# A change to a kernel

A Trainium2 kernel in raw Bass. Each change is traced through the code before it is run; then its result is given, and at the end why.

## The inputs

The reference program's inputs, by name, type and shape:

~~~text
x: float32 [16, 256, 256]
ctx_1024: float32 [16, 256, 256]
L0_xattn_gamma_media: float32 [256]
L0_xattn_beta_media: float32 [256]
L0_xattn_gamma_lat: float32 [256]
L0_xattn_beta_lat: float32 [256]
L0_xattn_Wq: float32 [256, 1024]
L0_xattn_bq: float32 [1024]
L0_xattn_Wkv: float32 [256, 2048]
L0_xattn_bkv: float32 [2048]
L0_xattn_Wo: float32 [1024, 256]
L0_xattn_bo: float32 [256]
L0_ffn_W1: float32 [1024, 256]
L0_ffn_b1: float32 [1024]
L0_ffn_W2: float32 [256, 1024]
L0_ffn_b2: float32 [256]
L0_ffn_scale: float32 []
L1_xattn_Wq_w: float32 [256, 256]
L1_xattn_Wq_b: float32 [256]
L1_xattn_Wk_w: float32 [256, 256]
L1_xattn_Wk_b: float32 [256]
L1_xattn_Wv_w: float32 [256, 256]
L1_xattn_Wv_b: float32 [256]
L1_ffn_Wg: float32 [8, 256, 256]
L1_ffn_Wu: float32 [8, 256, 256]
L1_ffn_Wd: float32 [8, 256, 256]
L1_ffn_Wr: float32 [256, 8]
L1_ffn_temperature: float32 [1]
~~~

## The kernel

This version passes the check below. Parts that the changes do not touch are left out, as marked.

~~~python
import concourse.bass as bass
from concourse import mybir
from contextlib import ExitStack
from dataclasses import dataclass
from typing import Any, Callable
F32 = mybir.dt.float32
F32R = mybir.dt.float32r
ACT = mybir.ActivationFunctionType
ALU = mybir.AluOpType
AX = mybir.AxisListType
P = 128
B = 16
S = 256
# ... lines 14 to 64 left out
    def __init__(self, names, first, before=None, step=0, turn=None):
        self.names, self.first, self.before = names, first, before
# ... lines 67 to 78 left out
def latent_attention(nc, ctx, mem, x, ctx_in, x1, g_media, b_media, g_lat, b_lat, Wq, bq, Wkv, bkv, Wo, bo):
# ... lines 80 to 87 left out
    def slot(h, prev, nxt):
# ... lines 89 to 95 left out
        if h < KT:
            out.append(("V", KT + h))
        if h >= H - 2:
            out += [("V", 2 * (h - H + 2)), ("V", 2 * (h - H + 2) + 1)]
        return out + [("T", h, 0), ("T", h, 1)]
    def last_slot(h):
        out = [("K", h + 2)] if h + 2 < H else []
        if h == 0:
            out += [("Q", 1), ("O", H - 1)] + [("V", KT + j) for j in range(KT)]
# ... lines 105 to 113 left out
    opening = [("V", 0), ("V", 1), ("K", 0), ("Q", 0), ("K", 1), ("V", 2), ("V", 3)]
# ... lines 115 to 183 left out
    def is_ahead(b):
        return isinstance(b, int) and b == B - 2
# ... lines 186 to 188 left out
    def weight_part(part):
        n = int(part[1])
        tiles = {"V": (raw_v, wvh, wvl), "K": (raw_k, wkh, wkl), "Q": (raw_q, wqh, wql), "O": (raw_o, woh, wol)}[part[0]]
# ... lines 192 to 197 left out
    def sync(sp, other):
        def load(part):
# ... lines 200 to 202 left out
            else:
                w = {"V": Wkv[:, INNER:], "K": Wkv[:, 0:INNER], "Q": Wq}[part[0]]
# ... lines 205 to 289 left out
    def scalar(act, other):
# ... lines 291 to 310 left out
        def high_half(order, i):
# ... lines 312 to 323 left out
            elif name[0] == "V":
# ... lines 325 to 336 left out
        for i in range(len(opening)):
# ... lines 338 to 340 left out
            if opening[i] == ("V", 2):
# ... lines 342 to 372 left out
    def vector(dve, other):
# ... lines 374 to 421 left out
        def low_half(order, i):
# ... lines 423 to 435 left out
            elif name[0] == "V":
# ... lines 437 to 517 left out
    def tensor(pe, other):
# ... lines 519 to 533 left out
        def scores(b, h, order, i):
            pe.wait_ge(ring_lo, order.done(("K", h), i))
            pe.wait_ge(ring_lo, order.done(("Q", h // 2), i))
            for t in range(ST):
                if not (isinstance(b, int) and b == 0 and h == 0):
# ... lines 539 to 542 left out
        def fill(order, i, b):
# ... lines 544 to 557 left out
            elif name[0] == "V":
# ... lines 559 to 584 left out
        for i in range(len(opening)):
            pe.wait_ge(kv_ready, 1 if opening[i] in (("V", 0), ("V", 1)) else 2)
# ... lines 587 to 590 left out
        def turn(order, b, prev, nxt):
            i = 0
            for h in range(H):
# ... lines 594 to 600 left out
                for j, name in enumerate(names):
                    if not prev and (h, name) in ((0, ("V", KT)), (2, ("K", 4)), (2, ("Q", 2))):
# ... lines 603 to 632 left out
def ffn_attention_experts(nc, ctx, mem, first, x1, z, ctxT, out, W1T, b1, W2T, b2, scale, Wq, bq, Wk, bk, WvT, bv, Wg, Wu,
                          Wd, Wr, temp):
    HID = W1T.shape[2]
    HC = HID // P
    E = Wg.shape[0]
# ... lines 638 to 643 left out
    BANK = {("H", 0): 0, ("H", 1): 1, ("H", 2): 2, ("H", 3): 3, "Y0": 0, "Y1": 1, "V": 2, "B": 0,
# ... lines 645 to 666 left out
    wr_two, wr_raw = put("low", "wr_two", [P, DC, 2, E], F32R), put("low", "wr_raw", [P, DC, E])
    index = put("low", "index", [P, E])
# ... lines 669 to 679 left out
    HROW = S + 16
    hh, hl = (put("w_values", n, [P, HC, HROW], F32R, odd=0) for n in ("hh", "hl"))
    Q, V, PT = (slice(n, n + 3, 2) for n in (1, 4, 5))
# ... lines 683 to 688 left out
    once = {"K": (wk_raw, mh, ml), "Q": (wq_raw, cth, ctl), "V": (wv_raw, wvh, wvl)}
# ... lines 690 to 696 left out
    sig, dist, near, wz, fb, top, mask, wts = (
        put("values0", n, [P, ST, E]) for n in ("sig", "dist", "near", "wz", "fb", "top", "mask", "wts"))
    top_at = put("values0", "top_at", [P, ST, E], mybir.dt.uint32)
# ... lines 700 to 703 left out
    for e in range(E):
# ... lines 705 to 712 left out
    OWN = {("H", 0): ps_c, ("H", 1): ps_x, ("H", 2): ps_c, ("H", 3): ps_x, "Y0": ps_c, "Y1": ps_x, "A": ps_c,
           "M": ps_c, "UV": ps_x, "B": ps_x, "V": ps_c, "Q": ps_x, "S": ps_c, "T": ps_x, "O": ps_x}
    def bank(n, name):
        return OWN[name] if isinstance(n, int) and n == 0 and name in OWN else ring[BANK[name]]
    small_in = sem("small_in")
    w1_in, w2_in, wqkv_in = sem("w1_in"), sem("w2_in"), sem("wqkv_in")
    expert_in = [sem(f"expert_in{e}") for e in range(E)]
# ... lines 720 to 729 left out
    def of_each(what, names):
        return {n: sem(f"{what}_{n if isinstance(n, str) else n[0] + str(n[1])}") for n in names}
# ... lines 732 to 741 left out
    gate_full, up_full, silu_done, he_ready, he_hi, he_lo, down_full, acc_ready = (
        sem(n) for n in ("gate_full", "up_full", "silu_done", "he_ready", "he_hi", "he_lo", "down_full", "acc_ready"))
# ... lines 744 to 782 left out
    def sync(sp):
# ... lines 784 to 788 left out
        def rows_spread(n):
# ... lines 790 to 795 left out
            if not (isinstance(n, int) and n == 0):
# ... lines 797 to 817 left out
        def beside(h, done):
# ... lines 819 to 823 left out
            if done == "input":
# ... lines 825 to 827 left out
                for name, w in (("K", Wk), ("Q", Wq), ("V", WvT)):
# ... lines 829 to 834 left out
                sp.wait_ge(first.sems["sim_full"], B * E * ST)
# ... lines 836 to 843 left out
                for e in range(5, E):
                    experts_in(e)
        def rest():
            sp.sem_inc(out_done, 16)
            def turn(t, chain, more, more2, warm):
                if more2:
                    rows_load(t + 2)
                if more:
# ... lines 852 to 855 left out
                if more2:
                    rows_spread(t + 2)
                take(acc_ready, t * E + 2)
# ... lines 859 to 862 left out
    def gpsimd(pool):
# ... lines 864 to 894 left out
        def weight_low(n, w, q):
            take(w_hi[w], n * 4 + q + 1)
            raw, high, low = (w_piece(w, q, tile) for tile in W[w])
            nc.gpsimd.tensor_tensor(low, raw, f32(high), ALU.subtract).then_inc(w_lo[w], 1)
# ... lines 899 to 904 left out
        def early(h):
            if h == 4:
                for e in range(E):
# ... lines 908 to 913 left out
        def ahead(h):
# ... lines 915 to 932 left out
            if h == 7:
                weight_low(0, "1", 0)
                weight_low(0, "1", 1)
        def beside(h, done):
            if (h, done) == (0, "begin"):
                rstd_of(0, "A")
            if (h, done) == (0, "probs"):
                weight_low(0, "1", 2)
                weight_low(0, "1", 3)
            if (h, done) == (1, "probs"):
                for q in range(4):
                    weight_low(0, "2", q)
            if (h, done) == (2, "probs"):
                odd_scaled(1)
            if (h, done) == (3, "probs"):
# ... lines 948 to 951 left out
                nc.gpsimd.tensor_copy(wr[:, :, 0:2 * E].rearrange("p c (z e) -> p c z e", z=2), f32(wr_two[:]))\
# ... lines 953 to 972 left out
            if (h, done) == (7, "probs"):
                rstd_of(0, "C")
                for q in range(4):
                    weight_low(1, "1", q)
        def rest():
            def turn(t, chain, more, more2, warm):
                if more:
# ... lines 980 to 984 left out
                if more:
# ... lines 986 to 990 left out
                if more:
                    rstd_of(t + 1, "A")
                    if more2:
# ... lines 994 to 999 left out
    def scalar(act):
# ... lines 1001 to 1029 left out
        def context_high(t):
            act.wait_ge(ct_in, t * 16 + 16)
            raw = gel[0].rearrange("p (c s) -> p c s", c=DC) if isinstance(t, int) and t == 0 else ct_raw[:]
            nc.scalar.activation(cth[:], raw, ACT.Copy).then_inc(ct_hi, 1)
        def silu(i, e):
            act.wait_ge(gate_full, i * E + e + 1)
            nc.scalar.activation(act_e[:, e % 2, :], ps_g[:], ACT.Silu).then_inc(silu_done, 1)
        def hidden_high(i, e):
            act.wait_ge(he_ready, i * E + e + 1)
            nc.scalar.activation(heh[:, e % 2].rearrange("p c s -> p (c s)"), act_e[:, e % 2, :], ACT.Copy)\
                .then_inc(he_hi, 1)
        def gelu_high(t, n):
# ... lines 1042 to 1050 left out
            nc.scalar.activation(hh[:, 2 * n:2 * n + 2, 0:S], gel[n % 2].rearrange("p (c s) -> p c s", c=2),
# ... lines 1052 to 1055 left out
        def queries_high(t):
            act.wait_ge(full["Q"], t + 1)
            cd = halves(bank(t, "Q"))
            for k in range(DC):
                last = nc.scalar.activation(hh[:, Q.start + 2 * k, 0:S], cd[:, k, :], ACT.Identity,
# ... lines 1061 to 1069 left out
        def c_high(t):
            act.wait_ge(up_full, t * E)
# ... lines 1072 to 1095 left out
        def beside(h, done):
            if (h, done) == (0, ("V", 5)):
# ... lines 1098 to 1111 left out
            if (h, done) == (3, ("T", 3, 1)):
                attention_weight_high("Q")
                attention_weight_high("V")
# ... lines 1115 to 1119 left out
            if (h, done) == (4, ("T", 4, 1)):
                copy_high(0, "V", hh[:, V, 0:S])
# ... lines 1122 to 1126 left out
            if (h, done) == (6, ("O", 5)):
                copy_high(0, "T", hh[:, PT, 0:S])
# ... lines 1129 to 1147 left out
        def rest():
            def turn(t, chain, more, more2, warm):
# ... lines 1150 to 1170 left out
                if more:
# ... lines 1172 to 1175 left out
                if chain:
                    copy_high(t, "V", hh[:, V, 0:S])
                experts(3)
                if more:
# ... lines 1180 to 1182 left out
                if more:
# ... lines 1184 to 1189 left out
                if more:
# ... lines 1191 to 1196 left out
                if more:
                    weight_high(t + 1, "1", 0)
                    weight_high(t + 1, "1", 1)
                if chain:
                    copy_high(t, "T", hh[:, PT, 0:S])
                silu(i, 6)
                hidden_high(i, 6)
                if more:
# ... lines 1205 to 1209 left out
                if more:
# ... lines 1211 to 1213 left out
                if more:
# ... lines 1215 to 1217 left out
                if more2:
# ... lines 1219 to 1222 left out
                if more:
# ... lines 1224 to 1229 left out
    def vector(dve):
# ... lines 1231 to 1241 left out
        def norm_apply(n, w, src):
            dve.wait_ge(rstd_ready[w], n + 1)
            for k in range(ST):
                last = nc.vector.tensor_scalar(ln[:, k, :], src[:, k, :], mv[:, k, 0:1], rstd[:, k:k + 1],
                                               ALU.subtract, ALU.mult)
            last.then_inc(ln_ready[w], 1)
        def rows_stats(n):
            dve.wait_ge(rows_in, n * 16 + 16)
            nc.vector.bn_stats(row_stats[:], first_rows[:]).then_inc(row_step, 1)
            take(row_step, n * 2 + 1)
            nc.vector.bn_aggr(row_mv[:], row_stats[:]).then_inc(row_step, 1)
        def rows_apply(n):
            dve.wait_ge(row_rstd_step, n * 2 + 2)
            nc.vector.tensor_scalar(first_rows[:], first_rows[:], row_mv[:, 0:1], row_rstd[:], ALU.subtract, ALU.mult)\
                .then_inc(rows_ready, 1)
        def weight_low(n, w, q):
            dve.wait_ge(w_hi[w], n * 4 + q + 1)
            raw, high, low = (w_piece(w, q, tile) for tile in W[w])
            nc.vector.tensor_tensor(low, raw, f32(high), ALU.subtract).then_inc(w_lo[w], 1)
        def attention_weight_low(name, done):
            dve.wait_ge(wqkv_hi, done)
            raw, high, low = once[name]
            nc.vector.tensor_tensor(low[:], raw[:], f32(high[:]), ALU.subtract).then_inc(wqkv_lo, 1)
        def folded_biases():
            dve.wait_ge(m_full, 1)
            nc.vector.tensor_scalar(v_b[:], OWN["UV"][:, 0:D], QSCALE, None, ALU.mult)
            nc.vector.tensor_reduce(sums[:], OWN["UV"][:, D:D + 6].rearrange("p (n z) -> p n z", z=2), AX.X, ALU.add)\
                .then_inc(uv_step, 1)
            dve.wait_ge(uv_step, 1)
            nc.vector.tensor_scalar(shift[:], sums[:, 0:1], QSCALE, None, ALU.mult)
            nc.vector.tensor_scalar(sums[:, 1:3], sums[:, 1:3], QSCALE, None, ALU.mult).then_inc(uv_step, 1)
        def folded_low():
            dve.wait_ge(wqkv_hi, 4)
            nc.vector.scalar_tensor_tensor(ml[:], halves(OWN["M"]), QSCALE, f32(mh[:]), ALU.mult, ALU.subtract)\
                .then_inc(wqkv_lo, 1)
        def expert_low(e, j):
            dve.wait_ge(warm_hi, 3 * e + j + 1)
            if e > 1:
                dve.wait_ge(warm_lo, 3 * e + j)
            raw, dh, dl = expert_piece(e, j)
            nc.vector.tensor_tensor(dl, raw, f32(dh), ALU.subtract).then_inc(warm_lo, 1)
        def context_low(t):
            dve.wait_ge(ct_hi, t + 1)
            raw = gel[0].rearrange("p (c s) -> p c s", c=DC) if isinstance(t, int) and t == 0 else ct_raw[:]
            nc.vector.tensor_tensor(ctl[:], raw, f32(cth[:]), ALU.subtract).then_inc(ct_lo, 1)
        def hidden(i, e):
            dve.wait_ge(silu_done, i * E + e + 1)
            dve.wait_ge(up_full, i * E + e + 1)
            nc.vector.tensor_tensor(act_e[:, e % 2, :], act_e[:, e % 2, :], ps_u[:], ALU.mult).then_inc(he_ready, 1)
        def hidden_low(i, e):
            dve.wait_ge(he_hi, i * E + e + 1)
            nc.vector.tensor_tensor(hel[:, e % 2].rearrange("p c s -> p (c s)"), act_e[:, e % 2, :],
                                    f32(heh[:, e % 2]).rearrange("p c s -> p (c s)"), ALU.subtract)\
                .then_inc(he_lo, 1)
        def weigh(i, e):
            dve.wait_ge(down_full, i * E + e + 1)
            if e == 0:
                dve.wait_ge(wts_ready, i + 1)
                dve.wait_ge(out_done, i * 16 + 16)
            else:
                dve.wait_ge(acc_ready, i * E + e + 2)
            for k in range(ST):
                last = nc.vector.scalar_tensor_tensor(acc[:, k, :], ps_d[e % 2][:, k * D:(k + 1) * D],
                                                      wts[:, k, e:e + 1], (x3_s if e == 0 else acc)[:, k, :],
                                                      ALU.mult, ALU.add)
            last.then_inc(acc_ready, 1)
        def gelu_low(t, n):
            dve.wait_ge(hi["H", n], t + 1)
            nc.vector.tensor_tensor(hl[:, 2 * n:2 * n + 2, 0:S], gel[n % 2].rearrange("p (c s) -> p c s", c=2),
                                    f32(hh[:, 2 * n:2 * n + 2, 0:S]), ALU.subtract).then_inc(lo["H", n], 1)
        def copy_low(n, name, dl, dh):
            dve.wait_ge(hi[name], n + 1)
            nc.vector.tensor_tensor(dl, halves(bank(n, name)), f32(dh), ALU.subtract).then_inc(lo[name], 1)
        def queries_low(t):
            dve.wait_ge(hi["Q"], t + 1)
            cd = halves(bank(t, "Q"))
            for k in range(DC):
                last = nc.vector.scalar_tensor_tensor(hl[:, Q.start + 2 * k, 0:S], cd[:, k, :], sums[:, 1 + k:2 + k],
                                                      f32(hh[:, Q.start + 2 * k, 0:S]), ALU.add, ALU.subtract)
            last.then_inc(lo["Q"], 1)
        def second_residual(t):
            dve.wait_ge(y_full, t * ST + ST)
            dve.wait_ge(x1_biased, t + 1)
            if not (isinstance(t, int) and t == 0):
                dve.wait_ge(acc_ready, (t - 1) * E + 3)
            for k in range(ST):
                last = nc.vector.tensor_tensor(x2_s[:, k, :], bank(t, f"Y{k}")[:, 0:D], x1_s[:, k, :], ALU.add)
            last.then_inc(x2_ready, 1)
            dve.wait_ge(x2_ready, t + 1)
        def bias_x1(n):
            dve.wait_ge(ln_ready["A"], n + 1)
            nc.vector.tensor_tensor(x1_s[:], x1_s[:], b2_b[:].unsqueeze(1).to_broadcast([P, ST, D]), ALU.add)\
                .then_inc(x1_biased, 1)
        def bias_x2(n):
            dve.wait_ge(ln_ready["B"], n + 1)
            nc.vector.tensor_tensor(x2_s[:], x2_s[:], bv_b[:].unsqueeze(1).to_broadcast([P, ST, D]), ALU.add)\
                .then_inc(x2_biased, 1)
        def row_shifts(n):
            dve.wait_ge(ln_ready["B"], n + 1)
            for k in range(ST):
                last = nc.vector.scalar_tensor_tensor(pr[:, k, :], ln[:, k, :], 1.0, v_b[:], ALU.mult, ALU.mult,
                                                      accum_out=row_sum[:, k:k + 1])
            last.then_inc(shift_in, 1)
            take(shift_in, n + 1)
            nc.vector.tensor_scalar(row_shift[:], row_sum[:], shift[:, 0:1], None, ALU.add).then_inc(shift_ready, 1)
        def maxima(t):
            dve.wait_ge(full["S"], t + 1)
            nc.vector.tensor_reduce(nmax[:], halves(bank(t, "S")), AX.X, ALU.max, negate=True)\
                .then_inc(max_ready, 1)
            dve.wait_ge(max_ready, 2 * t + 1)
            dve.wait_ge(shift_ready, t + 1)
            for k in range(ST):
                last = nc.vector.scalar_tensor_tensor(peak[:, k:k + 1], nmax[:, k:k + 1], row_shift[:, k:k + 1],
                                                      row_shift[:, k:k + 1], ALU.subtract, ALU.add)
            last.then_inc(max_ready, 1)
        def inverses(t):
            dve.wait_ge(hi["S"], t + 1)
            nc.vector.reciprocal(rinv[:], rsum[:]).then_inc(lo["S"], 1)
        def third_residual(t):
            dve.wait_ge(full["O"], t + 1)
            dve.wait_ge(x2_biased, t + 1)
            dve.wait_ge(lo["S"], t + 1)
            cd = halves(bank(t, "O"))
            for k in range(ST):
                last = nc.vector.scalar_tensor_tensor(x3_s[:, k, :], cd[:, k, :], rinv[:, k:k + 1], x2_s[:, k, :],
                                                      ALU.mult, ALU.add)
            last.then_inc(lo["O"], 1)
            dve.wait_ge(lo["O"], t + 1)
        def scores_sum(t):
            dve.wait_ge(full["R"], 2 * t + 2)
            nc.vector.tensor_reduce(dist[:], ring[BANK["R"]][:, S:2 * S].rearrange("p (t m) -> p t m", t=ST)[:, :, 0:2 * E]
                                    .rearrange("p t (z e) -> p t e z", z=2), AX.X, ALU.add)\
                .then_inc(lo["R"], 1)
        ROUTE = 14
        def distances(t):
            dve.wait_ge(hi["R"], 2 * t + 2)
            nc.vector.tensor_scalar(sig[:], sig[:], 0.5, 0.5, ALU.mult, ALU.add).then_inc(sig_ready, 1)
            dve.wait_ge(sig_ready, t + 1)
            nc.vector.tensor_scalar(dist[:], sig[:], GOLDEN_CENTER, None, ALU.subtract)
            nc.vector.tensor_scalar(near[:], sig[:], GOLDEN_LOWER, None, ALU.is_ge).then_inc(route_step, 1)
            dve.wait_ge(route_step, t * (ROUTE + 1) + 1)
            nc.vector.scalar_tensor_tensor(near[:], sig[:], GOLDEN_UPPER, near[:], ALU.is_le, ALU.mult)
            nc.vector.scalar_tensor_tensor(dist[:], dist[:], -1.0, dist[:], ALU.mult, ALU.max)\
                .then_inc(dist_ready, 1)
        def routing(i, part):
            v = nc.vector
            tiles = range(ST)
            def wide(a):
                return a[:].unsqueeze(2).to_broadcast([P, ST, E])
            stages = [
                [lambda: v.tensor_tensor(wz[:], wz[:], near[:], ALU.mult)] +
                [lambda k=k: v.max(top[:, k, :], fb[:, k, :]) for k in tiles],
                [lambda: v.reduce_sum(wsum[:], wz[:], AX.X)] +
                [lambda k=k: v.max_index(top_at[:, k, :], top[:, k, :], fb[:, k, :]) for k in tiles],
                [lambda: v.tensor_scalar(none_in[:], wsum[:], 1e-8, None, ALU.is_lt),
                 lambda: v.tensor_copy(top_f[:], top_at[:, :, 0:2])],
                [lambda: v.tensor_scalar(some_in[:], none_in[:], -1.0, 1.0, ALU.mult, ALU.add)] +
                [lambda k=k: v.tensor_scalar(mask[:, k, :], index[:], top_f[:, k, 0:1], None, ALU.is_equal)
                 for k in tiles],
                [lambda k=k: v.scalar_tensor_tensor(mask[:, k, :], index[:], top_f[:, k, 1:2],
                                                    mask[:, k, :], ALU.is_equal, ALU.add) for k in tiles],
                [lambda: v.tensor_tensor(fb[:], fb[:], mask[:], ALU.mult),
                 lambda: v.tensor_tensor(wz[:], wz[:], wide(some_in), ALU.mult)],
                [lambda: v.reduce_sum(fsum[:], fb[:], AX.X)],
                [lambda: v.tensor_scalar(fsum[:], fsum[:], 1e-8, None, ALU.max)],
                [lambda: v.reciprocal(fsum[:], fsum[:])],
                [lambda: v.tensor_tensor(fsum[:], fsum[:], none_in[:], ALU.mult)],
                [lambda k=k: v.scalar_tensor_tensor(wz[:, k, :], fb[:, k, :], fsum[:, k:k + 1], wz[:, k, :],
# ... lines 1410 to 1436 left out
        def ahead(h):
            if h == 1:
                rows_stats(0)
            if h == 2:
                rows_apply(0)
            if h == 4:
                rows_stats(1)
            if h == 6:
                rows_apply(1)
        def beside(h, done):
            if (h, done) == (0, "begin"):
                dve.sem_inc(acc_ready, 2)
                dve.wait_ge(x1_in, 16)
                norm_stats(0, "A", x1_s)
            if (h, done) == (0, ("K", 2)):
                norm_apply(0, "A", x1_s)
            if (h, done) == (0, ("V", 5)):
                copy_low(0, "A", xtl[:], xth[:])
            if (h, done) == (1, ("K", 3)):
                gelu_low(0, 0)
            if (h, done) == (1, ("O", 0)):
                gelu_low(0, 1)
            if (h, done) == (1, ("T", 1, 1)):
                gelu_low(0, 2)
            if (h, done) == (2, ("K", 4)):
                gelu_low(0, 3)
                bias_x1(0)
            if (h, done) == (3, "maxima"):
                attention_weight_low("K", 1)
            if (h, done) == (3, ("T", 3, 1)):
                attention_weight_low("Q", 2)
                attention_weight_low("V", 3)
            if (h, done) == (4, "begin"):
                second_residual(0)
                norm_stats(0, "B", x2_s)
            if (h, done) == (4, ("K", 6)):
                norm_apply(0, "B", x2_s)
                folded_biases()
                folded_low()
                context_low(0)
            if (h, done) == (4, ("O", 3)):
                dve.wait_ge(x1_in, 32)
                norm_stats(1, "A", x1_s)
                copy_low(0, "B", xtl[:], xth[:])
                row_shifts(0)
            if (h, done) == (4, ("T", 4, 1)):
                norm_apply(1, "A", x1_s)
                copy_low(0, "V", hl[:, V, 0:S], hh[:, V, 0:S])
                bias_x2(0)
            if (h, done) == (5, "maxima"):
                queries_low(0)
            if (h, done) == (5, ("T", 5, 1)):
                maxima(0)
                rows_stats(2)
            if (h, done) == (6, "maxima"):
                inverses(0)
            if (h, done) == (6, ("O", 5)):
                copy_low(0, "T", hl[:, PT, 0:S], hh[:, PT, 0:S])
            if (h, done) == (6, ("T", 6, 1)):
                copy_low(1, "A", xtl[:], xth[:])
                rows_apply(2)
            if (h, done) == (7, ("T", 7, 1)):
                third_residual(0)
                norm_stats(0, "C", x3_s)
                for j in range(2):
                    expert_low(0, j)
            if (h, done) == (8, ("O", 7)):
                norm_apply(0, "C", x3_s)
                expert_low(0, 2)
            if (h, done) == (8, "residual"):
                copy_low(0, "C", xcl[:], xch[:])
                for j in range(3):
                    expert_low(1, j)
                hidden(0, 0)
                scores_sum(0)
                hidden_low(0, 0)
                distances(0)
                for q in range(4):
                    weight_low(1, "2", q)
        def rest():
            def turn(t, chain, more, more2, warm):
# ... lines 1518 to 1527 stand in the diff
                routing(i, 0)
                hidden(i, 2)
                routing(i, 1)
                if chain:
                    context_low(t)
                hidden_low(i, 2)
                routing(i, 2)
# ... lines 1535 to 1555 stand in the diff
                if more:
                    dve.wait_ge(x1_in, t * 16 + 32)
                    norm_stats(t + 1, "A", x1_s)
                hidden(i, 4)
                if chain:
                    bias_x2(t)
                hidden_low(i, 4)
# ... lines 1563 to 1568 stand in the diff
                    maxima(t)
                if warm:
                    for j in range(3):
                        expert_low(6, j)
                hidden(i, 5)
                hidden_low(i, 5)
                if chain:
                    inverses(t)
                weigh(i, 4)
                if chain:
                    copy_low(t, "T", hl[:, PT, 0:S], hh[:, PT, 0:S])
                if warm:
                    for j in range(3):
                        expert_low(7, j)
                if more and not warm:
                    weight_low(t + 1, "1", 0)
                hidden(i, 6)
                if chain:
                    third_residual(t)
                    norm_stats(t, "C", x3_s)
                if more:
                    copy_low(t + 1, "A", xtl[:], xth[:])
                weigh(i, 5)
                if chain:
                    norm_apply(t, "C", x3_s)
                hidden_low(i, 6)
                hidden(i, 7)
                if more:
                    weight_low(t + 1, "1", 0 if warm else 1)
                hidden_low(i, 7)
                if chain:
                    copy_low(t, "C", xcl[:], xch[:])
                if more and warm:
                    weight_low(t + 1, "1", 1)
                if more2:
                    rows_apply(t + 2)
                weigh(i, 6)
                weigh(i, 7)
                if more:
                    weight_low(t + 1, "1", 2)
                if chain:
                    hidden(t, 0)
                    scores_sum(t)
                if more:
                    weight_low(t + 1, "1", 3)
# ... lines 1614 to 1622 stand in the diff
        def product(out, parts, left_h, left_l, right_h, right_l):
            for n, part in enumerate(parts):
                lh, ll, rh, rl = left_h(part), left_l(part), right_h(part), right_l(part)
                nc.tensor.matmul(out, lh, rh, start=(n == 0), stop=False)
                nc.tensor.matmul(out, lh, rl, start=False, stop=False)
                last = nc.tensor.matmul(out, ll, rh, start=False, stop=(n == len(parts) - 1))
            return last
        def transposed(n, name):
            pe.wait_ge(ln_ready[name], n + 1)
            cd = halves(bank(n, name))
            for c in range(DC):
                for k in range(ST):
                    last = nc.tensor.transpose(cd[:, c, k * P:(k + 1) * P], ln[:, k, c * P:(c + 1) * P], ident[:])
            last.then_inc(full[name], 1)
        def h_fill(t, n):
            cd = halves(bank(t, ("H", n)))
            for k in range(2):
                cols = slice((2 * n + k) * P, (2 * n + k + 1) * P)
                last = product(cd[:, k, :], range(DC), lambda c: w1h[:, c, cols], lambda c: w1l[:, c, cols],
                               lambda c: xth[:, c, :], lambda c: xtl[:, c, :])
            last.then_inc(full["H", n], 1)
        def y_fill(t, k):
            q = slice(k * P, (k + 1) * P)
            product(bank(t, f"Y{k}")[:, 0:D], range(HC), lambda c: hh[:, c, q], lambda c: hl[:, c, q],
                    lambda c: w2_rows(w2h)[:, c, :], lambda c: w2_rows(w2l)[:, c, :]).then_inc(y_full, 1)
        def fold():
            v, sums_at = OWN["UV"][:, 0:D], OWN["UV"][:, D:D + 6]
            product(v, range(DC), lambda c: bk_wide[:, c, 0, :], lambda c: bk_wide[:, c, 1, :], lambda c: cth[:, c, :],
                    lambda c: ctl[:, c, :])
            for n in range(3):
                for c in range(DC):
                    for z, w in enumerate((mh, ml)):
                        st = bk_wide[:, c, z, :] if n == 0 else w[:, c, (n - 1) * P:n * P]
                        last = nc.tensor.matmul(sums_at[:, 2 * n:2 * n + 2], st, bqk[:, 0, c, :],
                                                start=(c == 0 and z == 0), stop=(c == DC - 1 and z == 1))
            last.then_inc(m_full, 1)
            cd = halves(OWN["M"])
            for k in range(DC):
                cols = slice(k * P, (k + 1) * P)
                last = product(cd[:, k, :], range(DC), lambda c: cth[:, c, cols], lambda c: ctl[:, c, cols],
                               lambda c: mh[:, c, :], lambda c: ml[:, c, :])
            last.then_inc(m_full, 1)
        def q_fill(t):
            cd = halves(bank(t, "Q"))
            for k in range(DC):
                cols = slice(k * P, (k + 1) * P)
                last = product(cd[:, k, :], range(DC), lambda c: mh[:, c, cols], lambda c: ml[:, c, cols],
                               lambda c: xth[:, c, :], lambda c: xtl[:, c, :])
            last.then_inc(full["Q"], 1)
        def v_fill(t):
            cd = halves(bank(t, "V"))
            for k in range(ST):
                q = slice(k * P, (k + 1) * P)
                last = product(cd[:, k, :], range(DC), lambda c: cth[:, c, q], lambda c: ctl[:, c, q],
                               lambda c: wvh[:, c, :], lambda c: wvl[:, c, :])
            last.then_inc(full["V"], 1)
        def s_fill(t):
            cd = halves(bank(t, "S"))
            for k in range(ST):
                q = slice(k * P, (k + 1) * P)
                last = product(cd[:, k, :], range(DC), lambda c: hh[:, Q.start + 2 * c, q], lambda c: hl[:, Q.start + 2 * c, q],
                               lambda c: cth[:, c, :], lambda c: ctl[:, c, :])
            last.then_inc(full["S"], 1)
        def t_fill(t):
            pe.wait_ge(hi["S"], t + 1)
            cd = halves(bank(t, "T"))
            for k in range(ST):
                for q in range(ST):
                    last = nc.tensor.transpose(cd[:, k, q * P:(q + 1) * P], pr[:, q, k * P:(k + 1) * P], ident[:])
            last.then_inc(full["T"], 1)
        def o_fill(t):
            pe.wait_ge(lo["T"], t + 1)
            cd = halves(bank(t, "O"))
            for k in range(ST):
                q = slice(k * P, (k + 1) * P)
                last = product(cd[:, k, :], range(ST), lambda c: hh[:, PT.start + 2 * c, q], lambda c: hl[:, PT.start + 2 * c, q],
                               lambda c: hh[:, V.start + 2 * c, 0:S], lambda c: hl[:, V.start + 2 * c, 0:S])
            last.then_inc(full["O"], 1)
        def r_fill(t):
            for c in range(DC):
# ... lines 1703 to 1718 left out
        def gate(i, e, opening=False):
            if not opening:
                pe.wait_ge(silu_done, i * E + e)
            into(ps_g, 0, e).then_inc(gate_full, 1)
        def up(i, e, opening=False):
            if not opening:
                pe.wait_ge(he_ready, i * E + e)
            into(ps_u, 1, e).then_inc(up_full, 1)
        def down(i, e):
            pe.wait_ge(he_lo, i * E + e + 1)
            pe.wait_ge(acc_ready, i * E + e + 1)
# ... lines 1730 to 1739 left out
        def beside(h, done):
            if (h, done) == (0, ("V", 5)):
# ... lines 1742 to 1777 left out
            if (h, done) == (5, ("O", 4)):
                pe.wait_ge(lo["V"], 1)
# ... lines 1780 to 1792 left out
            if (h, done) == (8, ("W", 1)):
                pe.wait_ge(lo["C"], 1)
                pe.wait_ge(warm_lo, 3)
                pe.wait_ge(first.sems["exp_done"], B * E * ST)
# ... lines 1797 to 1800 left out
        def rest():
            pe.wait_ge(first.sems["x1_ready"], B)
            def turn(t, chain, more, more2, warm):
# ... lines 1804 to 1857 left out
                if chain:
                    pe.wait_ge(lo["V"], t + 1)
                    o_fill(t)
                if more:
# ... lines 1862 to 1948 left out
~~~

## The check

Each version is built for the chip and then run in the instruction-level simulator with its race detector on. The run must end, and the outputs must be finite and agree with the reference within bounds. A version can fail by a data race, a semaphore race, a deadlock, NaN or inf, wrong values, a read of memory that it has not written, or a refusal by the build. The simulator fills memory that was never written with NaN and refuses most reads of bytes that still belong to an earlier tile.

## Change 1, to the kernel above

~~~diff
--- before.py
+++ after.py
@@ -1518,10 +1518,12 @@
                 i = t - 1
                 hidden(i, 1)
                 if chain and not warm:
-                    weight_low(t, "2", 2)
+                    weight_low(t, "2", 0)
                 hidden_low(i, 1)
                 if chain:
                     if not warm:
+                        weight_low(t, "2", 1)
+                        weight_low(t, "2", 2)
                         weight_low(t, "2", 3)
                     for n in range(HC // 2):
                         gelu_low(t, n)
@@ -1535,21 +1537,18 @@
                 if chain:
                     bias_x1(t)
                 routing(i, 3)
-                weigh(i, 0)
-                if more2:
-                    rows_stats(t + 2)
                 if chain:
                     second_residual(t)
                     norm_stats(t, "B", x2_s)
-                weigh(i, 1)
+                weigh(i, 0)
                 if chain:
                     norm_apply(t, "B", x2_s)
                 hidden(i, 3)
-                if chain:
+                weigh(i, 1)
+                hidden_low(i, 3)
+                if chain:
+                    copy_low(t, "V", hl[:, V, 0:S], hh[:, V, 0:S])
                     row_shifts(t)
-                hidden_low(i, 3)
-                if chain:
-                    copy_low(t, "V", hl[:, V, 0:S], hh[:, V, 0:S])
                 weigh(i, 2)
                 if chain:
                     copy_low(t, "B", xtl[:], xth[:])
@@ -1563,6 +1562,8 @@
                 if chain:
                     queries_low(t)
                 weigh(i, 3)
+                if more2:
+                    rows_stats(t + 2)
                 if more:
                     norm_apply(t + 1, "A", x1_s)
                 if chain:
@@ -1614,9 +1615,6 @@
                 if chain:
                     hidden_low(t, 0)
                     distances(t)
-                if more:
-                    weight_low(t + 1, "2", 0)
-                    weight_low(t + 1, "2", 1)
             sections_of(dve, turn)
         return Beside(early, ahead, beside, rest)
     def tensor(pe):
~~~

### Trace

1. Hunks, in order.
 - a: `weight_low(t, "2", 2)` becomes `weight_low(t, "2", 0)`; pieces 1 and 2 now precede 3, all under `chain and not warm`. Touches the W2 low tiles, `w_hi["2"]`, `w_lo["2"]`.
 - b: `rows_stats(t + 2)` leaves its place after `weigh(i, 0)`. `second_residual(t)` and `norm_stats(t, "B", x2_s)` now come before `weigh(i, 0)`. Touches `x2_s`, `acc_ready`, `y_full`, `x1_biased`, `x2_ready`.
 - c: `weigh(i, 1)` moves behind `norm_apply(t, "B")` and `hidden(i, 3)`; `hidden_low(i, 3)` and `copy_low(t, "V")` go before `row_shifts(t)`.
 - d: `rows_stats(t + 2)` is placed after `weigh(i, 3)`. Touches `row_stats`, `row_mv`, `row_step`.
 - e: `weight_low(t + 1, "2", 0)` and `(…, 1)` leave the end of the turn.

2. Hunks a and e, counts. Each piece waits `w_hi[w] >= n * 4 + q + 1` and adds 1 to `w_lo[w]`. For batch 1, `beside` at (8, "residual") runs `weight_low(1, "2", q)` for q = 0..3. Batch 2 formerly had 0 and 1 at the end of turn 1 and 2, 3 in turn 2; it now has 0, 1, 2, 3 in turn 2, with waits 9, 10, 11, 12. Four increments per batch in the same order, so the numbering holds, provided turn 2 is the first with `not warm`; the loop driver is left out. Whether another engine waits on pieces 0 and 1 before the new place is in left-out lines, and nothing is claimed from it.

3. Hunk b, the count of `acc_ready`. The opening does `dve.sem_inc(acc_ready, 2)`. Each `weigh(i, e)` ends in `last.then_inc(acc_ready, 1)`. After `weigh(i, e)` the value is 2 + i*E + e + 1 = i*E + e + 3. Cross-check against readers: `weigh(i, 1)` waits `i * E + 1 + 2` = i*E + 3, exactly `weigh(i, 0)` finished. `down(i, 2)` waits i*E + 3, which is `ps_d[0]` released by that same `weigh(i, 0)`. The sync side takes `t * E + 2`, all E of each of t batches. The three agree that no other increments enter.

4. Does `second_residual(t)` ask for something that now comes later? Its wait is:
 `if not (isinstance(t, int) and t == 0): dve.wait_ge(acc_ready, (t - 1) * E + 3)`.
 With i = t - 1 this is i*E + 3, the value that `weigh(i, 0)` produces. In the old order `weigh(i, 0)` preceded it on the Vector queue. In the new order `routing(i, 3)` is followed by `second_residual(t)`, and `weigh(i, 0)` stands behind it.
 First trip, t = 1, i = 0: before any weigh the value is 2; the wait asks for 3. The only increment to 3 is at the end of `weigh(0, 0)`, later on the same queue. A middle trip, t = 7, would ask for 6E + 3 with 6E + 2 present. The last chained trip, t = 15, would ask for 14E + 3 with 14E + 2 present.
 The exemption covers t = 0 only, and that call is the one in `beside` at (4, "begin"). The Trainium skill's ScalarE/VectorE/GpSimdE rule is strict FIFO queues, with TensorE alone pulling weight loads ahead; the Vector engine therefore cannot reach `weigh(0, 0)` past its blocked wait. The stop is real.

5. Could another engine free it? PE's `down(0, 0)` and `down(0, 1)` need only 1 and 2, already met, but they raise `down_full`, not `acc_ready`. `down(0, 2)` needs 3 and blocks too. Sync's `take(acc_ready, t * E + 2)` is a wait. No printed line outside `weigh` and the opening increments the semaphore, and the exact thresholds of step 3 would break if one did. The cycle is the Vector queue against itself.

6. Hunk c. `weigh(i, 1)` still follows `weigh(i, 0)`, and its `acc_ready` threshold stays exact. `hidden(i, 3)` waits on `silu_done` and `up_full`. `hidden_low(i, 3)` waits on `he_hi`, raised by ACT after `he_ready`. `copy_low(t, "V")` waits on `hi["V"]`; the bank and operands are unchanged. `row_shifts(t)` waits `ln_ready["B"]`, incremented earlier in `norm_apply`. None is reached in turn 1 after the block.

7. Hunk d. `rows_stats(t + 2)` still precedes `rows_apply(t + 2)` late in the turn, which waits `row_rstd_step`; its own `row_step` numbering keeps one pair per batch. `rows_in` is raised by a load already due. The GpSimd side between them is partly left out; no printed line shows a fault.

8. Weighing. The self-wait of step 4 is certain on every schedule, in the first chained turn, before the moved W2 pieces of later batches matter. Operands and space are unchanged, so the build has no new rule to refuse. The forecast is that Vector stands at `acc_ready >= 3` with 2 present, the other engines pile up behind it, and the run ends as a deadlock.

Verdict before the run: it deadlocks (chance of passing: 2 in 100).

### Result

The version deadlocked.

~~~text
DeadlockException: Deadlock detected!
simulate(): machine quiescent with 38 timeline(s) still parked — deadlock:
  core 0 I-1044: parked on SemWait { wait: SyncWait { sync_type: semaphore, id: 227, ant_name: Some("b_var_ready_B"), wait_mode: sem_ge_imm, wait_value: Some(2), wait_reg: None }, receive_overhead_ns: 8 }
  core 0 I-2072: parked on SemWait { wait: SyncWait { sync_type: semaphore, id: 243, ant_name: Some("b_he_ready"), wait_mode: sem_ge_imm, wait_value: Some(4), wait_reg: None }, receive_overhead_ns: 8 }
  core 0 I-363: parked on SemWait { wait: SyncWait { sync_type: semaphore, id: 217, ant_name: Some("b_x2_ready"), wait_mode: sem_ge_imm, wait_value: Some(2), wait_reg: None }, receive_overhead_ns: 0 }
  core 0 I-3933: parked on SemWait { wait: SyncWait { sync_type: semaphore, id: 247, ant_name: Some("b_acc_ready"), wait_mode: sem_ge_imm, wait_value: Some(3), wait_reg: None }, receive_overhead_ns: 7 }
[cut]
~~~

## Trying a fix

Step 4 found this fault: the parked `b_acc_ready` wait of 3 is I-3933's line and matches `second_residual(1)`, queued ahead of `weigh(0, 0)`, which would raise 2 to 3. Order is restored and the wait kept.

~~~diff
--- before.py
+++ after.py
@@ -1538,8 +1538,8 @@
                     bias_x1(t)
                 routing(i, 3)
+                weigh(i, 0)
                 if chain:
                     second_residual(t)
                     norm_stats(t, "B", x2_s)
-                weigh(i, 0)
                 if chain:
                     norm_apply(t, "B", x2_s)
~~~

`weigh(i, 0)` again raises `acc_ready` to i*E + 3 before `second_residual(t)` waits for that count, and still reads `x3_s` first. The delayed `weigh(i, 1)`, `row_shifts`, `rows_stats` and second-weight pieces stay as changed. No allocation or increment total changes. The remaining risk is a left-out wait for early `w_lo["2"]` pieces or `row_step`, which could be a second deadlock hidden by the first; printed orders suggest none. Chance of passing: 82 in 100.

The patched version passed the check.

The run confirms that `weigh(i, 0)` before `second_residual(t)` ends the self-wait; the patched version was not run on a chip. It cures the deadlock but keeps the old order of these two calls, giving up that part of hunk b. The parked wait for 3 also matches `down(0, 2)`, not `second_residual(1)` alone.

## Why change 1 failed

The deciding rule is that an engine stream cannot pass its own unmet wait. It follows from the code, with the Trainium skill's strict FIFO for VectorE. Before the change, `weigh(i, 0)` stood ahead of `second_residual(t)` on the Vector stream, so the count was met when the wait was reached.

`weigh(i, 0)` reads `ps_d[0]`, `x3_s` and `wts` and writes `acc`, none named in `second_residual`. A chip would hang too (not run).

The trace in hindsight. The forecast was right for the right cause; step 4 decided it, after step 3 had fixed the count. The result agrees with step 5 that nothing else supplies the missing increment. Step 5 rested on an inference there, since lines of the other engines are left out, as is the body of `take`. Step 2 rested on the unseen loop driver and on unseen readers of the W2 pieces. Step 7 left the GpSimd lines open. The patched version keeps the moves of hunks a, c, d and e and passed, which settles those doubts for the simulator. Of hunk b it keeps the removal of `rows_stats(t + 2)` from its old place, but not `second_residual(t)` ahead of `weigh(i, 0)`. No second fault showed.

To carry over. When a helper call is moved earlier on an engine, evaluate every wait inside the helper at its first non-exempt trip, and check that the increment that meets it does not now come later on the same engine, or on another engine behind a wait that only a later instruction of this engine can meet.
